# A change to a kernel

A Trainium2 kernel in raw Bass. Each change is traced through the code before it is run; then its result is given, and at the end why.

## The inputs

The reference program's inputs, by name, type and shape:

~~~text
x: float32 [1, 48, 128, 128]
L0_conv_qkv_w: float32 [144, 48]
L0_conv_dw_w: float32 [144, 1, 3, 3]
L0_conv_proj_w: float32 [48, 48]
L0_conv_temperature: float32 [1, 1, 1]
L1_conv_w_in: float32 [288, 48]
L1_conv_w_dw: float32 [288, 1, 3, 3]
L1_conv_fft_mask: float32 [288, 1, 1, 8, 5]
L1_conv_w_out: float32 [48, 144]
L2_conv_A_log: float32 [192, 192]
L2_conv_D_param: float32 [192]
L2_conv_W_B: float32 [192, 192]
L2_conv_b_B: float32 [192]
L2_conv_W_C: float32 [192, 192]
L2_conv_b_C: float32 [192]
L2_conv_W_dt: float32 [192, 192]
L2_conv_b_dt: float32 [192]
L3_conv_w1_off: float32 [48, 48, 3, 3]
L3_conv_b1_off: float32 [48]
L3_conv_w2_off: float32 [4, 48, 1, 1]
L3_conv_b2_off: float32 [4]
L3_conv_w1_mod: float32 [48, 48, 3, 3]
L3_conv_b1_mod: float32 [48]
L3_conv_w2_mod: float32 [48, 48, 1, 1]
L3_conv_b2_mod: float32 [48]
~~~

## The kernel

This version passes the check below. Parts that the changes do not touch are left out, as marked.

~~~python
import numpy as np
from contextlib import ExitStack
import concourse.bass as bass
from concourse import mybir
F32 = mybir.dt.float32
BF16 = mybir.dt.bfloat16
F16 = mybir.dt.float16
I32 = mybir.dt.int32
U32 = mybir.dt.uint32
ALU = mybir.AluOpType
ACT = mybir.ActivationFunctionType
AX = mybir.AxisListType
ds = bass.ds
# ... lines 14 to 21 left out
BLK = 512
P = 128
# ... lines 24 to 26 left out
    def sb(self, name, shape, dt=F32):
        return self.ctx.enter_context(self.nc.sbuf_tensor(f"{self.tag}_{name}", shape, dt))
# ... lines 29 to 121 left out
def wait_past(eng, sem, value):
    if not isinstance(value, int) or value > 0:
        eng.wait_ge(sem, value)
# ... lines 125 to 130 left out
        rows = x_split[0:SPAN, ds((row0 + dy) * W, 4 * W)].rearrange("c (r w) -> c r w", w=W)
        o0, o1 = max(0, -dx), W - max(0, dx)
        for half in range(2):
# ... lines 134 to 145 left out
QUADS = KQUARTER // KT
UNITS = 2 * QUADS
# ... lines 148 to 165 left out
        ln = Names(nc, layer, "a")
# ... lines 167 to 194 left out
        scale = n.sb("scale", [P, 2 * C + 8])
# ... lines 196 to 199 left out
        loaded, proj_loaded, cleared, padded, prepared = (n.sem(s) for s in (
            "loaded", "proj_loaded", "cleared", "padded", "prepared"))
# ... lines 202 to 352 left out
def conv3x3_pair(nc, psum, w_split, x_split, x_pair, rows0, signal):
# ... lines 354 to 356 left out
    for k, (half, dy, dx, source) in enumerate(steps):
        o0, o1 = max(0, -dx), W - max(0, dx)
        for b, row0 in enumerate(rows0):
            ins = nc.tensor.matmul(out[b][:, :, o0:o1], w_split[half][:, 3 * (dy + 1) + dx + 1, :],
# ... lines 361 to 363 left out
def project_qkv(nc, image, norm, out_w, halves, values, x_split, x_pair, qk_split, v_split, ones, most):
    with ExitStack() as ctx:
# ... lines 366 to 369 left out
        unit = n.sb("unit", [SPAN, BLK])
# ... lines 371 to 378 left out
        cleared, x_high, lowered_dve, lowered_act, x_low = (n.sem(s) for s in (
            "cleared", "x_high", "lowered_dve", "lowered_act", "x_low"))
        qk_conv, v_conv, squared, norms, rooted, inverse, unit_ready, hi_ready, lo_ready = (n.sem(s) for s in (
# ... lines 382 to 514 left out
        def _(act):
            def split_high(k):
                nc.scalar.activation(x_split[LO, QUARTERS[k]], image[HI, QUARTERS[k]], ACT.Identity, bias=shift,
                                     scale=rstd).then_inc(x_high, 1)
            def lower(k):
                nc.scalar.activation(image[LO, QUARTERS[k]], image[HI, QUARTERS[k]], ACT.Identity, bias=shift,
                                     scale=rstd).then_inc(lowered_act, 1)
# ... lines 522 to 550 left out
def attend(nc, image, halves, values, out_scale, bound, temp, stats):
    with ExitStack() as ctx:
# ... lines 553 to 565 left out
        sums = n.ps("sums", [P, 2, BLK])
# ... lines 567 to 576 left out
        def load_rows(eng, dst, r, src, signal):
            p0 = r * GROUP
            eng.dma_start(dst[p0:p0 + GROUP, 0:CHUNKS - 1, :],
                          src[0:full].rearrange("(j p) q -> p j q", p=GROUP)).then_inc(signal, 16)
            eng.dma_start(dst[p0:p0 + tail, CHUNKS - 1, :], src[full:full + tail]).then_inc(signal, 16)
# ... lines 582 to 628 left out
        def _(pe):
            def score(n):
                b, g, slot = n // QUADS, n % QUADS, n // QUADS % 2
                if g == 0:
                    pe.wait_ge(q_loaded[slot], 128 * (b // 2 + 1))
# ... lines 634 to 645 left out
            def weigh_high(u):
                b, g, slot = u // UNITS, u % UNITS, u // UNITS % 2
# ... lines 648 to 655 left out
            def weigh_low(u):
                g, slot = u % UNITS, u // UNITS % 2
# ... lines 658 to 671 left out
        def _(act):
# ... lines 673 to 679 left out
            for u in range(ALL_UNITS):
                act.wait_ge(scores_ready, u + 1)
                wait_past(act, used, u + 1 - RING)
                nc.scalar.activation(prob[:, u % RING, :], scores[:, u % SLOTS_S, :], ACT.Exp, bias=bound[:, 0:1],
                                     scale=temp[:, 0:1]).then_inc(prob_ready, 1)
# ... lines 685 to 734 left out
PATCH = 8
HALF = PATCH // 2
# ... lines 737 to 740 left out
SLAB = PATCH + 2
# ... lines 742 to 750 left out
def patch_filter_layer(nc, image, gmean, norm, sems, ident, d, stats, kept_image, kept):
    with ExitStack() as ctx:
# ... lines 753 to 776 left out
        loaded, masks_loaded, dwa_loaded, cleared, made = (n.sem(s) for s in (
            "loaded", "masks_loaded", "dwa_loaded", "cleared", "made"))
        staged, turned, turned_copied, spectrum, spectrum_copied, mixed, masked, inverted, placed, halo = (
            n.sem(s) for s in ("staged", "turned", "turned_copied", "spectrum", "spectrum_copied", "mixed", "masked",
# ... lines 781 to 785 left out
        def load_masks(sp):
            for dst, src in ((mask[0:64, :], d["mask"]), (mask[64:P, :], d["mask"]), (mask2[0:64, :], d["mask_mirror"]),
                             (mask2[64:P, :], d["mask_mirror"])):
                sp.dma_start(dst, src).then_inc(masks_loaded, 16)
# ... lines 790 to 804 left out
        def make_diagonals(act):
            act.wait_ge(dwa_loaded, 16)
            for t in range(TAPS):
                nc.scalar.activation(diag[:, t, :], ident[:, :], ACT.Copy, scale=dwa[:, t:t + 1]).then_inc(made, 1)
# ... lines 809 to 836 left out
        def _(pe):
            def depthwise(k, ph, taps):
                for t in taps:
# ... lines 840 to 843 left out
                    for out, row0, nrow in ((ps_d, 0, HALF), (ps_m, HALF, PE_ROWS - HALF)):
                        src = slab_a[:, ph, t // 3 + row0:t // 3 + row0 + nrow, t % 3:t % 3 + W]
# ... lines 846 to 858 left out
            def transform(r, hf, ph, conv, out):
# ... lines 860 to 878 left out
                for t in range(4):
                    wait_past(pe, masked, q * 4 + max(0, t - 1))
                    nc.tensor.matmul(ps_y[:, t % 2, 0:MIX], spec[:, t, :], w_in[:, :], start=True,
                                     stop=True).then_inc(mixed, 1)
                for b, c0 in ((0, 0), (1, P)):
                    use = hf * 3 + b
                    wait_past(pe, placed, q * 3 + b - 1)
                    for t in range(4):
                        if b == 0:
                            pe.wait_ge(masked, q * 4 + t + 1)
# ... lines 889 to 921 left out
        def _(act):
            def stage(r, hf):
                q = r * 2 + hf
                wait_past(act, turned, q)
                src = image[HI, ds(r * (PATCH * W) + W, PATCH * W)].rearrange(
                    "c (y p x) -> c p y x", y=PATCH, x=PATCH)[:, 8 * hf:8 * hf + 8]
                dst = staged_x.rearrange("c (p y x) -> c p y x", y=PATCH, x=PATCH)
                nc.scalar.activation(dst, src, ACT.Identity, bias=norm[HI, 1:2], scale=norm[HI, 0:1]).then_inc(staged, 1)
# ... lines 930 to 940 left out
            def place(r, hf, ph, b):
# ... lines 942 to 945 left out
                if b < 2:
                    slab = (slab_a, slab_b)[b]
                    dst = slab[:, ph, 2:SLAB, columns].rearrange("c y (p x) -> c y p x", x=PATCH)
                    src = ps_i[:, use % 2, :].rearrange("c (p y x) -> c y p x", y=PATCH, x=PATCH)
                else:
                    dst = slab_c[:, ph, 2:HALF + 2, columns].rearrange("c y (p x) -> c y p x", x=PATCH)
                    src = ps_i[0:SPAN, use % 2, 0:BLK // 2].rearrange("c (p y x) -> c y p x", y=HALF, x=PATCH)
                nc.scalar.copy(dst, src).then_inc(placed, 1)
# ... lines 954 to 1023 left out
        def _(dve):
            def tap(sem, acc, slab, w, k, t, ph, row0, nrow):
                if t > 0:
                    dve.wait_ge(sem, k * TAPS + t)
                src = slab[:, ph, row0 + t // 3:row0 + t // 3 + nrow, t % 3:t % 3 + W]
                out = acc[:, ph, 0:nrow, :]
                if t == 0:
                    ins = nc.vector.tensor_scalar(out, src, w[:, t:t + 1], None, ALU.mult)
                else:
                    ins = nc.vector.scalar_tensor_tensor(out=out, in0=src, scalar=w[:, t:t + 1], in1=out,
                                                         op0=ALU.mult, op1=ALU.add)
                ins.then_inc(sem, 1)
# ... lines 1036 to 1067 left out
            def count(j):
                dve.wait_ge(added, j + 2)
                nc.vector.bn_stats(stats[HI, ds(j, 1), :].rearrange("c a b -> c (a b)"),
                                   image[HI, ds(j * BLK + W, BLK)]).then_inc(counted, 1)
            def mix(r, hf):
                q = r * 2 + hf
                for t in range(4):
# ... lines 1075 to 1077 left out
                    nc.vector.tensor_tensor(ym[:, t, :], ps_y[:, t % 2, 0:MIX], mask[:, :], ALU.mult).then_inc(masked, 1)
# ... lines 1079 to 1129 left out
D = C * WIN * WIN
D1 = D - P
NT = H // WIN
L = NT * NT
HALF_D = D // 2
GD = 6
NG = D // GD
CH = 1024
# ... lines 1138 to 1145 stand in the diff
SIGMOID_1 = float(1.0 / (1.0 + np.exp(-1.0)))
def scan_layer(nc, image, gmean, norm, sems, ident, d, stats, kept_image, kept):
    parts = nc.dram_tensor("parts", [D, 2, 3, L], BF16, kind="Internal").ap()
    y_rows = nc.dram_tensor("y_rows", [D, L], F32, kind="Internal").ap()
# ... lines 1150 to 1156 stand in the diff
    return y_rows, skip_rows, kept_image, returned
def project_tokens(nc, image, gmean, norm, sems, d, b_c, parts, skip_rows, kept, stats):
    with ExitStack() as ctx:
        n = Names(nc, ctx, "t")
        w_bc = n.sb("w_bc", [SPAN, WIN, 4, P])
        w_dt = n.sb("w_dt", [SPAN, WIN, D])
        w_u = n.sb("w_u", [SPAN, WIN, D])
        bias_bc = n.sb("bias_bc", [P, 4])
# ... lines 1165 to 1169 left out
        first = n.sb("first", [HALF_D, 2, BLK])
# ... lines 1171 to 1173 left out
        both = n.sb("both", [HALF_D, 2, BLK])
        rest = n.sb("rest", [HALF_D, 2, 2, BLK])
        part = n.sb("part", [HALF_D, 2, 3, 2, BLK], BF16)
        names = ("loaded", "cleared", "paired_dve", "paired_act", "dt_ready", "u_ready", "bc_ready", "bc_copied",
                 "absolute", "exponential", "logarithm", "softened", "positive", "softplus", "delta_u", "skipped",
                 "split", "low_split", "skip_stored", "part_stored0", "part_stored1")
        (loaded, cleared, paired_dve, paired_act, dt_ready, u_ready, bc_ready, bc_copied,
         absolute, exponential, logarithm, softened, positive, softplus, delta_u, skipped,
         split, low_split, skip_stored, part_stored0, part_stored1) = (n.sem(s) for s in names)
        part_stored = [part_stored0, part_stored1]
        nblk = L // BLK
        nload = 9
        def load_weights(sp):
            for dst, src in ((bias_bc[:, :], d["b_bc"]), (bias_dt[:, :], d["b_dt"]), (skip_w[:, :], d["skip"])):
                sp.dma_start(dst, src).then_inc(loaded, 16)
            sp.wait_ge(cleared, 3)
            for dst, src in ((w_bc, d["w_bc"]), (w_dt, d["w_dt"]), (w_u, d["w_pick"])):
                for rows, places in ((LO, slice(0, WIN)), (HI, slice(WIN, 2 * WIN))):
                    sp.dma_start(dst[rows], src[:, places]).then_inc(loaded, 16)
            sp.wait_ge(kept, 16 * 2 * NPR)
            sp.wait_ge(loaded, 16 * nload)
# ... lines 1195 to 1203 stand in the diff
            pool.wait_ge(cleared, 7)
        group_norm(nc, "gn2", image, gmean, norm, sems, False, beside_sync=load_weights, beside_pool=clear,
                   stats_ready=stats)
        ps_b = n.ps("ps_b", [P, 4, BLK])
        ps_dt = n.ps("ps_dt", [HALF_D, 2, BLK])
        ps_u = n.ps("ps_u", [HALF_D, 2, BLK])
        block = ctx.enter_context(nc.Block())
# ... lines 1211 to 1214 left out
        def _(sp):
            def tokens(i):
                for half in range(2):
                    rows = slice(half * HALF_D, (half + 1) * HALF_D)
                    sp.wait_ge(skipped, i * 2 + half + 1)
                    sp.nop(nofuse=True)
                    sp.dma_start(skip_rows[rows, ds(i * BLK, BLK)], skip[:, :]).then_inc(skip_stored, 16)
                    for k in range(3):
                        if k < 2:
                            sp.wait_ge(split, i * 6 + half * 3 + (1, 3)[k])
# ... lines 1225 to 1227 left out
                        sp.dma_start(parts[rows, :, k, ds(i * BLK, BLK)], part[:, half, k, :, :]).then_inc(
# ... lines 1229 to 1235 left out
        def _(pool):
            def low_parts(i):
                for half in range(2):
                    nlow = i * 4 + half * 2
                    pool.wait_ge(split, i * 6 + half * 3 + 3)
# ... lines 1241 to 1248 left out
        def _(pe):
            def project(out, w, i):
                for b in range(WIN):
                    rows = image[0:SPAN, ds(i * (16 * W) + W, 16 * W)].rearrange(
# ... lines 1253 to 1256 left out
            def deltas(i, first=False):
                for half in range(2):
# ... lines 1259 to 1261 left out
                    f = slice(half * HALF_D, (half + 1) * HALF_D)
                    project(ps_dt[:, half, :], lambda b: w_dt[:, b, f], i).then_inc(dt_ready, 1)
            def inputs(i, first=False):
                for half in range(2):
                    if not first:
                        pe.wait_ge(skipped, (i - 1) * 2 + half + 1)
                    pe.nop(nofuse=True)
                    f = slice(half * HALF_D, (half + 1) * HALF_D)
                    project(ps_u[:, half, :], lambda b: w_u[:, b, f], i).then_inc(u_ready, 1)
# ... lines 1271 to 1277 stand in the diff
            pe.wait_ge(paired_act, 1)
            deltas(0, True)
            stats(0, True)
            pe.wait_ge(paired_dve, 5)
            pe.wait_ge(paired_act, 3)
            deltas(1)
            inputs(0, True)
# ... lines 1285 to 1291 left out
        def _(act):
            def first_absolute(i):
                act.wait_ge(dt_ready, i * 2 + 2)
                wait_past(act, softened, i * 2)
                for half in range(2):
                    nc.scalar.activation(first[:, half, :], ps_dt[:, half, :], ACT.Abs,
                                         bias=bias_dt[:, half:half + 1]).then_inc(absolute, 1)
            def second_absolute(j):
                act.wait_ge(softened, j * 2 + 2)
                wait_past(act, softplus, j * 2)
                for half in range(2):
                    nc.scalar.activation(second[:, half, :], once[:, half, :], ACT.Abs,
                                         bias=bias_two[:, half:half + 1]).then_inc(absolute, 1)
            def exponentials(i, levels):
                for level, t in levels:
                    act.wait_ge(absolute, i * 4 + level * 2 + 2)
                    nc.scalar.activation(t[:, :, :], t[:, :, :], ACT.Exp, scale=-1.0).then_inc(exponential, 1)
            def logarithms(i, levels):
                for level, t in levels:
                    act.wait_ge(exponential, i * 2 + level + 1)
                    nc.scalar.activation(t[:, :, :], t[:, :, :], ACT.Ln, bias=1.0).then_inc(logarithm, 1)
            def copy_stats(i, ks):
# ... lines 1314 to 1326 stand in the diff
                first_absolute(i)
                exponentials(i, levels)
                copy_stats(i, (0, 1))
                logarithms(i, levels)
                copy_stats(i, (2, 3))
            act.sem_inc(absolute, 2)
            act.sem_inc(exponential, 1)
            act.sem_inc(logarithm, 1)
            for k in (0, 2, 3):
                nc.scalar.activation(rows_of(HI, k, 1), rows_of(HI, k, 1), ACT.Identity, bias=norm[HI, 1:2],
                                     scale=norm[HI, 0:1]).then_inc(paired_act, 1)
# ... lines 1338 to 1349 left out
        def _(dve):
# ... lines 1351 to 1363 left out
            def finish(j):
                for half in range(2):
# ... lines 1366 to 1369 left out
                    wait_past(dve, split, nsplit)
# ... lines 1371 to 1376 left out
                    nc.vector.tensor_scalar(skip[:, :], ps_u[:, half, :], skip_w[:, half:half + 1], SIGMOID_1,
# ... lines 1378 to 1380 left out
                    nc.vector.tensor_copy(part[:, half, 0, :, :], both[:, :, :]).then_inc(split, 1)
                    dve.wait_ge(split, nsplit + 1)
                    wait_past(dve, low_split, j * 4 + half * 2 - 2)
                    nc.vector.tensor_tensor(rest[:, half, :, :], both[:, :, :], part[:, half, 0, :, :],
                                            ALU.subtract).then_inc(split, 1)
                    dve.wait_ge(split, nsplit + 2)
                    nc.vector.tensor_copy(part[:, half, 1, :, :], rest[:, half, :, :]).then_inc(split, 1)
# ... lines 1388 to 1391 left out
            for k, part_k, a in ((1, LO, 0), (1, HI, 1), (2, LO, 0), (3, LO, 0)):
                pair(part_k, k, a)
# ... lines 1394 to 1399 left out
                soften(i)
                finish(i - 1)
                rectify(i)
            finish(nblk - 1)
def scan(nc, image, d, b_c, parts, y_rows, kept_image, returned):
    with ExitStack() as ctx:
        n = Names(nc, ctx, "h")
# ... lines 1407 to 1421 stand in the diff
        y = n.ps("y", [P, BLK])
        picked = n.ps("picked", [P, BLK])
# ... lines 1424 to 1432 stand in the diff
            def _(sp):
                for dst, src in ((decay[:, :], d["a_log"]), (spread_f, d["spread"]), (diagonal[:, :], d["diagonal"]),
                                 (pick[:, :], d["pick"])):
                    sp.dma_start(dst, src).then_inc(loaded, 16)
                sp.wait_ge(loaded, 64)
            @block.scalar
# ... lines 1439 to 1442 left out
            def _(dve):
# ... lines 1444 to 1446 left out
                nc.vector.memset(picked[:, :], 0.0).then_inc(negated, 1)
# ... lines 1448 to 1454 left out
        halves = [slice(h * BLK, (h + 1) * BLK) for h in range(CH // BLK)]
        @block.sync
        def _(sp):
            def load(g, c):
                wait_past(sp, delta_ready, g * STEPS + SLOTS * (c - 1))
                wait_past(sp, du_ready, g * STEPS + SLOTS * (c - 1))
                sp.nop(nofuse=True)
                src = parts[ds(g * GD, GD), :, :, c * CH:(c + 1) * CH].rearrange("f a p l -> (f a p) l")
                sp.dma_start(rows[0:ROWS_G, c % 2, :], src).then_inc(rows_loaded[c % 2], 16)
# ... lines 1464 to 1474 stand in the diff
                        load(g, c)
                    if c >= 2:
                        for half in range(2):
                            store(g, c - 2, half)
                    elif not first:
                        for half in range(2):
                            store(g - 1, NCH + c - 2, half)
            load(0, 0)
            load(0, 1)
            group(0, first=True)
            with sp.Fori(1, NG) as g:
                group(g)
            for c in range(NCH - 2, NCH):
# ... lines 1488 to 1494 stand in the diff
                s, c, slot = g * STEPS + k, k // SLOTS % NCH, k % SLOTS
                if slot == 0:
                    pe.wait_ge(rows_loaded[c % 2], (g * (NCH // 2) + k // SLOTS // 2 + 1) * 16)
                wait_past(pe, state_ready, s - 1)
                for cols in halves:
                    last = nc.tensor.matmul(keep[:, k % 2, cols], spread[:, 0, slot, :], rows[:, c % 2, cols],
                                            start=True, stop=True)
                last.then_inc(delta_ready, 1)
            def delta_u(g, k):
                s, c, slot = g * STEPS + k, k // SLOTS % NCH, k % SLOTS
                if slot == 0:
                    pe.wait_ge(rows_loaded[c % 2], (g * (NCH // 2) + k // SLOTS // 2 + 1) * 16)
                wait_past(pe, du_copied, s)
                for cols in halves:
# ... lines 1509 to 1561 stand in the diff
                s = g * STEPS + k
                act.wait_ge(du_ready, s + 1)
                wait_past(act, drive_ready, s - 2)
                nc.scalar.copy(du_sb[k % 3], du[:, :]).then_inc(du_copied, 1)
            def exponential(g, k):
                s = g * STEPS + k
                act.wait_ge(delta_ready, s + 1)
                nc.scalar.activation(keep[:, k % 2, :], keep[:, k % 2, :], ACT.Exp,
# ... lines 1570 to 1578 stand in the diff
                        copy_du(g, k + 2)
                    if not last or k + 1 < STEPS:
                        exponential(g, k + 1)
                    c, slot = k // SLOTS, k % SLOTS
                    if slot in (5, 8) and not (first and c == 0):
                        gy, cy = (g, c - 1) if c else (g - 1, NCH - 1)
                        copy_y(gy, cy, (slot - 5) // 3)
# ... lines 1586 to 1588 left out
            for g in range(NG):
                group(g, first=g == 0, last=g == NG - 1)
            act.wait_ge(state_ready, NG * STEPS)
            act.wait_ge(unit_ready, (NG * NCH - 1) * UNITS_Y)
            for k in range(2):
                px = slice(k * NPIX // 4, (k + 1) * NPIX // 4)
                act.dma_start(image[HI, W + px.start:W + px.stop], kept_image[:, px]).then_inc(returned[k], 16)
            for half in range(2):
                copy_y(NG - 1, NCH - 1, half)
        @block.vector
        def _(dve):
            def recur(g, k):
                s, c, slot = g * STEPS + k, k // SLOTS, k % SLOTS
                if slot == 0:
                    wait_past(dve, unit_ready, (g * NCH + c - 1) * UNITS_Y)
                dve.wait_ge(drive_ready, s + 1)
                dve.wait_ge(keep_ready, s + 1)
                initial = 0.0 if c == 0 else state[1 - c % 2][:, slot, CH - 1:CH]
                nc.vector.tensor_tensor_scan(out=state[c % 2][:, slot, :], data0=keep[:, k % 2, :],
# ... lines 1608 to 1624 stand in the diff
                    recur(g, k)
            for g in range(NG):
                group(g, first=g == 0)
            for slot in range(SLOTS):
                slot_extract(NG, 0, slot)
        @block.gpsimd
        def _(pool):
            def group(g):
                for k in range(STEPS):
                    s, c, slot = g * STEPS + k, k // SLOTS, k % SLOTS
                    pool.wait_ge(du_copied, s + 1)
                    wait_past(pool, state_ready, s - 2)
                    b = b_c[0 if slot < GD else 1]
                    nc.gpsimd.tensor_tensor(drive[k % 3], du_sb[k % 3], b[:, c * CH:(c + 1) * CH],
                                            ALU.mult).then_inc(drive_ready, 1)
            for g in range(NG):
# ... lines 1641 to 1662 left out
NTILE, PER = L // P, 4
NSUM = NTILE // PER
def box_layer(nc, image, gmean, norm, sems, ident, d, stats, out, y_rows, skip_rows, kept_image, returned):
    cells = nc.dram_tensor("cells", [NPIX, PAIR_ROW], F32, kind="Internal").ap()
    with ExitStack() as ctx:
# ... lines 1668 to 1674 left out
        b1 = n.sb("b1", [SPAN, 1])
# ... lines 1676 to 1682 left out
        columns, running, down = table_part[:, 0], table_part[:, 1], table_part[:, 2:4]
# ... lines 1684 to 1697 left out
        (cleared, loaded, absolute, made, summed, weights_made, rows_scaled, weights_split) = (n.sem(name) for name in (
            "cleared", "loaded", "absolute", "made", "summed", "weights_made", "rows_scaled", "weights_split"))
# ... lines 1700 to 1708 left out
        weighed, reduced, divided, turned, added, stored = (n.sem(name) for name in (
            "weighed", "reduced", "divided", "turned", "added", "stored"))
        pads = (slice(0, W), slice((1 + H) * W, (2 + H) * W))
        with ExitStack() as joining, nc.Block() as block:
# ... lines 1713 to 1726 left out
            def _(sp):
# ... lines 1728 to 1734 left out
                for dst, src in ((w1[:, :, LO], d["w1_off"]), (w1[:, :, HI], d["w1_mod"]), (b1[LO, :], d["b1_off"]),
# ... lines 1736 to 1739 left out
                    sp.dma_start(dst, src).then_inc(loaded, 16)
# ... lines 1741 to 1745 left out
            def _(pool):
# ... lines 1747 to 1752 left out
                def make(ins):
                    ins.then_inc(made, 1)
# ... lines 1755 to 1783 left out
            def _(pe):
                for k in range(NTILE):
# ... lines 1786 to 1790 left out
                    for place in range(4):
                        src = y_in[:, g % 2, k % PER, :].rearrange("p (c q) -> p q c", q=4)[:, place]
# ... lines 1793 to 1801 left out
            def _(dve):
# ... lines 1803 to 1808 left out
                for k in range(NTILE):
# ... lines 1810 to 1812 left out
                    for a in range(WIN):
                        px = image[HI, W + k * 4 * W:W + (k + 1) * 4 * W].rearrange(
                            "c (y a x b) -> c a y x b", a=WIN, b=WIN, x=NT)[:, a]
                        src = turned_y[:, k % 4, 2 * a:2 * a + 2, :].rearrange("c b (y x) -> c y x b", x=NT)
                        nc.vector.tensor_tensor(px, src, px, ALU.add).then_inc(y_added, 1)
# ... lines 1818 to 1830 left out
        def split_weights(pool):
            inv = row_scale[:, SPAN:2 * SPAN]
            nc.gpsimd.tensor_tensor(w1, w1, inv.unsqueeze(1).broadcast_to([C, 9, SPAN]), ALU.mult).then_inc(weights_made, 1)
# ... lines 1834 to 1848 left out
        def _(sp):
# ... lines 1850 to 1854 left out
            for i in range(NGROUP):
                sp.wait_ge(added, i + 1)
                sp.dma_start(out[:, i * BLK:(i + 1) * BLK], image[HI, i * BLK + W:(i + 1) * BLK + W]).then_inc(stored, 16)
            sp.wait_ge(stored, 16 * NGROUP)
# ... lines 1859 to 1943 left out
        def _(act):
            def split_high(k):
                nc.scalar.activation(x_split[LO, quarters[k]], image[HI, quarters[k]], ACT.Identity, bias=norm[HI, 1:2],
                                     scale=norm[HI, 0:1]).then_inc(x_high, 1)
            def lower(k):
                nc.scalar.activation(image[LO, quarters[k]], image[HI, quarters[k]], ACT.Identity, bias=norm[HI, 1:2],
                                     scale=norm[HI, 0:1]).then_inc(lower_act, 1)
            def activate(i):
                act.wait_ge(convolved, i + 1)
                wait_past(act, headed, i - 1)
                nc.scalar.activation(act1[:, i % 2, :], ps_c[:, i % 2, :], ACT.Gelu, bias=b1[:, 0:1],
                                     scale=back[:, 0:1]).then_inc(activated, 1)
# ... lines 1956 to 1969 left out
            for split in w_split:
                nc.scalar.copy(split[HI, :, :], split[LO, :, :]).then_inc(weights_split, 1)
# ... lines 1972 to 1994 left out
        def _(dve):
# ... lines 1996 to 2025 left out
            def row(y):
# ... lines 2027 to 2029 left out
                nc.vector.tensor_tensor(prod[:, :, :], got[:, s, :].rearrange("p (k c) -> p k c", c=C),
                                        weight[:, y, :].unsqueeze(2).broadcast_to([P, 16, C]), ALU.mult).then_inc(weighed, 1)
# ... lines 2032 to 2088 left out
class Boxes:
# ... lines 2090 to 2102 left out
        self.part = n.sb("x_part", [P, r, 2, 2, 2])
        self.area = n.sb("x_area", [P, H])
    def then(self, ins):
        self.count += 1
        ins.then_inc(self.step, 1)
# ... lines 2108 to 2112 left out
        rows = slice(y0, y1)
# ... lines 2114 to 2139 left out
    def weights(self, y0, y1):
        nc, then, r = self.nc, self.then, y1 - y0
        edge, pos, cell, fraction, part, size = (self.edge[:, 0:r], self.pos[:, 0:r], self.cell[:, 0:r], self.above[:, 0:r],
                                                 self.part[:, 0:r], self.size[:, 0:r])
        rows = slice(y0, y1)
# ... lines 2145 to 2152 left out
        for ey in range(2):
            for dy in range(2):
                dst = self.weight[:, rows, 8 * ey:8 * ey + 8].rearrange("p y (e b s) -> p y e b s", b=2, s=2)
# ... lines 2156 to 2161 left out
    def scales(self, p):
        rows = slice(p * PIECE_Y, (p + 1) * PIECE_Y)
# ... lines 2164 to 2166 left out
        self.then(tt(scales, scales, self.area[:, rows].unsqueeze(2).broadcast_to([P, PIECE_Y, C]), ALU.mult))
        self.then(self.nc.vector.reciprocal(scales, scales))
def real_fourier(m=PATCH):
    half = m // 2
# ... lines 2171 to 2173 left out
    y, x = np.meshgrid(np.arange(m), np.arange(m), indexing="ij")
    rows, freqs = [], []
    for ky, kx in pairs:
        a = 2 * np.pi * (ky * y + kx * x) / m
        rows += [np.cos(a).ravel() * np.sqrt(2) / m, np.sin(a).ravel() * np.sqrt(2) / m]
        freqs += [(ky, kx)] * 2
    for ky, kx in alone:
        rows.append(np.cos(2 * np.pi * (ky * y + kx * x) / m).ravel() / m)
        freqs.append((ky, kx))
    return np.array(rows), freqs
def constants():
    basis, _ = real_fourier()
    two = np.zeros((P, P))
    two[0:64, 0:64] = two[64:P, 64:P] = basis
    pixel = (np.arange(W, dtype=np.float32) + np.float32(0.5)) / np.float32(W) * np.float32(2) - np.float32(1)
    group = np.zeros((SPAN, SPAN), np.float32)
    group[64:, 64:] = np.kron(np.eye(C // 3), np.full((3, 3), 1 / 3))
    spread = np.zeros((GD, 2, 3, 2, SLOTS, P), np.float32)
    for f in range(GD):
        low, columns = (f, slice(0, HALF_K)) if f < GD // 2 else (f - GD // 2, slice(HALF_K, P))
        for kind in range(2):
            spread[f, kind, :, kind, f, :] = 1
            spread[f, kind, :, kind, GD + low, columns] = 1
# ... lines 2197 to 2203 stand in the diff
            pick[c, place, c, place] = 1
    pick = pick.reshape(C, 4, D)
    return {
        "gmean": group,
        "ident": np.eye(P, dtype=np.float32),
# ... lines 2209 to 2215 stand in the diff
        "fourier_fwd": np.ascontiguousarray(two.T).astype(np.float32),
    }
def mix_order(a, axis):
    a = np.moveaxis(a, axis, -1)
    out = np.zeros(a.shape[:-1] + (MIX,), a.dtype)
    out[..., 0:P] = a[..., 0:P]
    out[..., P:2 * P] = a[..., HID:HID + P]
# ... lines 2223 to 2225 left out
def host_layout(i):
    f = np.ascontiguousarray
# ... lines 2228 to 2232 left out
    def tiles(w):
        return np.stack([w[..., 0:P], np.concatenate([w[..., P:D]] * 2, -1)], -2)
    a = i["L2_conv_A_log"]
    first = a[:, 0:P].reshape(NG, GD, P)
    last = a[:, P:D].reshape(NG, 2, GD // 2, D1).transpose(0, 2, 1, 3).reshape(NG, GD // 2, P)
    a_log = np.concatenate([first, last], 1).reshape(NG * SLOTS, P).T
# ... lines 2239 to 2288 left out
        rows = scan_layer(nc, image, gmean, norm, sems, ident, d, stats, kept_image, kept)
# ... lines 2290 to 2301 left out
~~~

## The check

Each version is built for the chip and then run in the instruction-level simulator with its race detector on. The run must end, and the outputs must be finite and agree with the reference within bounds. A version can fail by a data race, a semaphore race, a deadlock, NaN or inf, wrong values, a read of memory that it has not written, or a refusal by the build. The simulator fills memory that was never written with NaN and refuses most reads of bytes that still belong to an earlier tile.

## Change 1, to the kernel above

~~~diff
--- before.py
+++ after.py
@@ -1138,8 +1138,12 @@
 NCH = L // CH
 SLOTS = GD + GD // 2
 STEPS = SLOTS * NCH
-TB = 32
+TB = 16
 UNIT = GD * TB
+HALF_UNITS = 4
+PAIRS = BLK // (2 * TB)
+PADDED = PAIRS * 3 * TB
+SECTIONS = BLK // (HALF_UNITS * TB)
 UNITS_Y = CH // P
 ROWS_G = GD * 2 * 3
 HALF_K = P // 2
@@ -1150,7 +1154,7 @@
     skip_rows = nc.dram_tensor("skip_rows", [D, L], F32, kind="Internal").ap()
     with ExitStack() as layer:
         ln = Names(nc, layer, "s")
-        b_c = [ln.sb(name, [P, L]) for name in ("b0", "b1", "c0", "c_even", "c_odd")]
+        b_c = [ln.sb(name, [P, L]) for name in ("b0", "b1")] + [ln.sb(name, [P, L // BLK, PADDED]) for name in ("c0", "c1")]
         project_tokens(nc, image, gmean, norm, sems, d, b_c, parts, skip_rows, kept, stats)
         returned = [ln.sem(f"returned{k}") for k in range(4)]
         scan(nc, image, d, b_c, parts, y_rows, kept_image, returned)
@@ -1195,9 +1199,10 @@
         def clear(pool):
             for t in (w_bc[:, :, :, :], w_dt[:, :, :], w_u[:, :, :]):
                 nc.gpsimd.memset(t, 0.0).then_inc(cleared, 1)
-            for k, t in enumerate((b_c[3][HALF_K:P, :], b_c[4][0:HALF_K, :])):
+            for k, t in enumerate((b_c[2], b_c[3])):
                 pool.wait_ge(cleared, 3 + k)
-                nc.gpsimd.memset(t, 0.0).then_inc(cleared, 1)
+                gaps = t[:, :, :].rearrange("p h (j e t) -> p (h j) e t", e=3, t=TB)[:, :, 1, :]
+                nc.gpsimd.memset(gaps, 0.0).then_inc(cleared, 1)
             pool.wait_ge(loaded, 16 * nload)
             nc.gpsimd.tensor_scalar(bias_neg[:, :], bias_dt[:, :], -1.0, None, ALU.mult).then_inc(cleared, 1)
             nc.gpsimd.tensor_scalar(bias_two[:, :], bias_dt[:, :], 2.0, None, ALU.mult).then_inc(cleared, 1)
@@ -1271,7 +1276,7 @@
             def stats(i, first=False):
                 for k in range(4):
                     if not first:
-                        pe.wait_ge(bc_copied, (i - 1) * 5 + (1, 2, 3, 5)[k])
+                        pe.wait_ge(bc_copied, (i - 1) * 4 + k + 1)
                     pe.nop(nofuse=True)
                     project(ps_b[:, k, :], lambda b: w_bc[:, b, k, :], i).then_inc(bc_ready, 1)
             pe.wait_ge(paired_dve, 1)
@@ -1314,13 +1319,13 @@
                 for k in ks:
                     act.wait_ge(bc_ready, i * 4 + k + 1)
                     act.nop(nofuse=True)
-                    if k < 3:
-                        nc.scalar.activation(b_c[k][:, ds(i * BLK, BLK)], ps_b[:, k, :], ACT.Identity,
-                                             bias=bias_bc[:, k:k + 1]).then_inc(bc_copied, 1)
+                    dst, src = b_c[k], ps_b[:, k, :]
+                    if k < 2:
+                        dst = dst[:, ds(i * BLK, BLK)]
                     else:
-                        for to, part_k in ((3, slice(0, HALF_K)), (4, slice(HALF_K, P))):
-                            nc.scalar.activation(b_c[to][part_k, ds(i * BLK, BLK)], ps_b[part_k, k, :], ACT.Identity,
-                                                 bias=bias_bc[part_k, k:k + 1]).then_inc(bc_copied, 1)
+                        dst = dst[:, ds(i, 1), :].rearrange("p h (j e t) -> p (h j) e t", e=3, t=TB)[:, :, 0:3:2, :]
+                        src = src.rearrange("p (e j t) -> p j e t", e=2, t=TB)
+                    nc.scalar.activation(dst, src, ACT.Identity, bias=bias_bc[:, k:k + 1]).then_inc(bc_copied, 1)
             levels = ((0, second), (1, first))
             def step(i):
                 second_absolute(i - 1)
@@ -1407,15 +1412,15 @@
         decay = n.sb("decay", [P, NG * SLOTS])
         spread = n.sb("spread", [P, 2, SLOTS, P], BF16)
         diagonal = n.sb("diagonal", [P, TB])
-        pick = n.sb("pick", [P, 4])
+        pick = n.sb("pick", [P, SECTIONS])
         rows = n.sb("rows", [P, 2, CH], BF16)
         state_odd = n.sb("state_odd", [P, SLOTS, CH])
-        y_sb = n.sb("y_sb", [P, 2, UNIT])
+        y_sb = n.sb("y_sb", [P, HALF_UNITS * UNIT])
         room = [image[:, W + k * CH:W + (k + 1) * CH] for k in range(NPIX // CH)]
         state_even = image[:, W:W + SLOTS * CH].rearrange("p (s t) -> p s t", t=CH)
         state = [state_even, state_odd[:, :, :]]
         drive, du_sb = room[SLOTS:SLOTS + 3], room[SLOTS + 3:SLOTS + 6]
-        masked = [room[SLOTS + 6][:, k * 2 * UNIT:(k + 1) * 2 * UNIT] for k in range(2)]
+        masked = [room[SLOTS + 6][:, k * HALF_UNITS * UNIT:(k + 1) * HALF_UNITS * UNIT] for k in range(2)]
         spread_f = state_odd[0:ROWS_G, 0:2 * SLOTS * P // CH + 1, :].rearrange("p s t -> p (s t)")[:, 0:2 * SLOTS * P]
         keep = n.ps("keep", [P, 2, CH])
         du = n.ps("du", [P, CH])
@@ -1424,9 +1429,9 @@
         loaded, decayed, negated = n.sem("loaded"), n.sem("decayed"), n.sem("negated")
         y_stored = [n.sem("y_stored0"), n.sem("y_stored1")]
         rows_loaded = [n.sem("rows_loaded0"), n.sem("rows_loaded1")]
-        names = ("delta_ready", "du_ready", "du_copied", "keep_ready", "drive_ready", "state_ready", "unit_ready",
+        names = ("delta_ready", "du_ready", "du_copied", "keep_ready", "drive_ready", "state_ready", "unit_lower", "unit_ready",
                  "extracted", "selected", "y_copied")
-        (delta_ready, du_ready, du_copied, keep_ready, drive_ready, state_ready, unit_ready, extracted, selected,
+        (delta_ready, du_ready, du_copied, keep_ready, drive_ready, state_ready, unit_lower, unit_ready, extracted, selected,
          y_copied) = (n.sem(s) for s in names)
         with nc.Block() as block:
             @block.sync
@@ -1464,11 +1469,10 @@
             def store(g, c, half):
                 sp.wait_ge(y_copied, (g * NCH + c) * 2 + half + 1)
                 sp.nop(nofuse=True)
-                for q in range(4):
-                    t0 = c * CH + half * BLK + q * P
-                    dst = y_rows[ds(g * GD, GD), t0:t0 + P].rearrange("f (b t) -> b f t", t=TB)
-                    sp.dma_start(dst, y_sb[32 * q:32 * q + 4, half, :].rearrange(
-                        "b (f t) -> b f t", t=TB)).then_inc(y_stored[half], 16)
+                t0, run = c * CH + half * BLK, HALF_UNITS * TB
+                dst = y_rows[ds(g * GD, GD), t0:t0 + BLK].rearrange("f (r x) -> r f x", x=run)
+                src = y_sb[32 * half:32 * half + SECTIONS, :].rearrange("r (f x) -> r f x", x=run)
+                sp.dma_start(dst, src).then_inc(y_stored[half], 16)
             def group(g, first=False):
                 for c in range(NCH):
                     if not (first and c < 2):
@@ -1488,7 +1492,7 @@
                 for half in range(2):
                     store(NG - 1, c, half)
             for stored in y_stored:
-                sp.wait_ge(stored, NG * NCH * 64)
+                sp.wait_ge(stored, NG * NCH * 16)
         @block.tensor
         def _(pe):
             def delta(g, k):
@@ -1509,53 +1513,72 @@
                     last = nc.tensor.matmul(du[:, cols], spread[:, 1, slot, :], rows[:, c % 2, cols],
                                             start=True, stop=True)
                 last.then_inc(du_ready, 1)
-            def unit(g, c, q):
-                h = state[c % 2]
-                w = (g * NCH + c) * UNITS_Y + q
+            def products(g, c, q, stat, k, e, last):
+                h, half, u = state[c % 2], q // HALF_UNITS, q % HALF_UNITS
+                half_d = GD // 2
+                if stat == 2:
+                    d0, d1, s0 = 0, GD, 0
+                else:
+                    d0, d1, s0 = (half_d, GD, GD) if last else (0, half_d, GD)
+                for tb in range(4):
+                    t0 = half * BLK + (e * 4 + tb) * HALF_UNITS * TB + u * TB
+                    col = (tb * HALF_UNITS + u) * 3 * TB + e * TB
+                    out = y[tb * 2 * TB:(tb + 1) * 2 * TB, u * UNIT + d0 * TB:u * UNIT + d1 * TB]
+                    ins = nc.tensor.matmul(out.rearrange("p (f t) -> p f t", t=TB), b_c[stat][k, c * 2 + half, col:col + 2 * TB],
+                                           h[k, s0:s0 + d1 - d0, t0:t0 + TB], start=stat == 2 and e == 0, stop=last and e == 1)
+                return ins
+            def unit_low(g, c, q):
                 if q == 0:
                     pe.wait_ge(state_ready, (g * NCH + c + 1) * SLOTS)
-                if q % 2 == 0:
-                    wait_past(pe, extracted, (g * NCH + c) * (UNITS_Y // 2) + q // 2)
-                half_d = GD // 2
-                for stat, d0, d1, s0 in ((2, 0, GD, 0), (3, 0, half_d, GD), (4, half_d, GD, GD)):
-                    for tb in range(4):
-                        t0 = q * P + tb * TB
-                        part = slice(tb * TB, (tb + 1) * TB)
-                        out = y[part, (q % 2) * UNIT + d0 * TB:(q % 2) * UNIT + d1 * TB].rearrange("p (f t) -> p f t", t=TB)
-                        last = nc.tensor.matmul(out, b_c[stat][:, c * CH + t0:c * CH + t0 + TB],
-                                                h[:, s0:s0 + d1 - d0, t0:t0 + TB], start=stat == 2, stop=stat == 4)
-                last.then_inc(unit_ready, 1)
+                if q % HALF_UNITS == 0:
+                    wait_past(pe, extracted, (g * NCH + c) * 2 + q // HALF_UNITS)
+                for e in range(2):
+                    products(g, c, q, 2, slice(0, P), e, False)
+                wait_past(pe, unit_ready, (g * NCH + c) * UNITS_Y + q)
+                for e in range(2):
+                    ins = products(g, c, q, 3, slice(0, HALF_K), e, False)
+                ins.then_inc(unit_lower, 1)
+            def unit_high(g, c, q):
+                pe.wait_ge(unit_lower, (g * NCH + c) * UNITS_Y + q + 1)
+                for e in range(2):
+                    ins = products(g, c, q, 3, slice(HALF_K, P), e, True)
+                ins.then_inc(unit_ready, 1)
             def select(g, c, i):
-                e = (g * NCH + c) * (UNITS_Y // 2) + i
+                e = (g * NCH + c) * 2 + i
                 pe.wait_ge(extracted, e + 1)
-                if i % 2 == 0:
-                    wait_past(pe, y_copied, (g * NCH + c) * 2 + i // 2)
-                for j in range(2):
-                    q = (2 * i + j) % 4
-                    last = nc.tensor.matmul(picked[32 * q:32 * q + 4, 0:UNIT], pick[:, :],
-                                            masked[i % 2][:, j * UNIT:(j + 1) * UNIT], start=True, stop=True)
-                last.then_inc(selected, 1)
-            def slot_steps(g, c, k, first=False):
-                if not (first and c == 0):
-                    gy, cy = (g, c - 1) if c else (g - 1, NCH - 1)
-                    if k % 2 == 0 and k >= 2:
-                        select(gy, cy, k // 2 - 1)
-                    if k < UNITS_Y:
-                        unit(gy, cy, k)
+                wait_past(pe, y_copied, e - 1)
+                nc.tensor.matmul(picked[32 * i:32 * i + SECTIONS, 0:HALF_UNITS * UNIT], pick[:, :], masked[i],
+                                 start=True, stop=True).then_inc(selected, 1)
+            def behind(g, c, first=False):
+                if first and c == 0:
+                    return None
+                return (g, c - 1) if c else (g - 1, NCH - 1)
+            def slot_low(g, c, k, first=False):
+                gc = behind(g, c, first)
+                if gc and k < UNITS_Y:
+                    unit_low(*gc, k)
+            def slot_high(g, c, k, first=False):
+                gc = behind(g, c, first)
+                if gc and k < UNITS_Y:
+                    unit_high(*gc, k)
+                if gc and k % HALF_UNITS == 0 and k:
+                    select(*gc, k // HALF_UNITS - 1)
             def group(g, first=False, last=False):
                 for k in range(STEPS):
                     if not last or k + 2 < STEPS:
                         delta_u(g, k + 2)
+                    slot_low(g, k // SLOTS, k % SLOTS, first)
                     if not last or k + 1 < STEPS:
                         delta(g, k + 1)
-                    slot_steps(g, k // SLOTS, k % SLOTS, first)
+                    slot_high(g, k // SLOTS, k % SLOTS, first)
             delta_u(0, 0)
             delta(0, 0)
             delta_u(0, 1)
             for g in range(NG):
                 group(g, first=g == 0, last=g == NG - 1)
             for k in range(SLOTS):
-                slot_steps(NG, 0, k)
+                slot_low(NG, 0, k)
+                slot_high(NG, 0, k)
         @block.scalar
         def _(act):
             def copy_du(g, k):
@@ -1570,9 +1593,12 @@
                                      scale=decay[:, ds(g * SLOTS + k // STEPS * SLOTS + k % SLOTS, 1)]).then_inc(keep_ready, 1)
             def copy_y(g, c, half):
                 m = (g * NCH + c) * 2 + half
-                act.wait_ge(selected, 2 * m + 2)
-                wait_past(act, y_stored[half], (g * NCH + c) * 64)
-                nc.scalar.activation(y_sb[:, half, :], picked[:, 0:UNIT], ACT.Copy, scale=SIGMOID_1).then_inc(y_copied, 1)
+                act.wait_ge(selected, m + 1)
+                wait_past(act, y_stored[half], (g * NCH + c) * 16)
+                rows = slice(32 * half, 32 * half + SECTIONS)
+                nc.scalar.activation(y_sb[rows, :].rearrange("r (f u t) -> r u f t", u=HALF_UNITS, t=TB),
+                                     picked[rows, 0:HALF_UNITS * UNIT].rearrange("r (u f t) -> r u f t", f=GD, t=TB),
+                                     ACT.Copy, scale=SIGMOID_1).then_inc(y_copied, 1)
             def group(g, first=False, last=False):
                 for k in range(STEPS):
                     if not last or k + 2 < STEPS:
@@ -1608,17 +1634,18 @@
                                              data1=drive[k % 3], initial=initial, op0=ALU.mult,
                                              op1=ALU.add).then_inc(state_ready, 1)
             def extract(g, c, i):
-                e = (g * NCH + c) * (UNITS_Y // 2) + i
-                dve.wait_ge(unit_ready, (g * NCH + c) * UNITS_Y + 2 * i + 2)
+                e = (g * NCH + c) * 2 + i
+                dve.wait_ge(unit_ready, (g * NCH + c) * UNITS_Y + (i + 1) * HALF_UNITS)
                 wait_past(dve, selected, e - 1)
                 split = "p (f t) -> p f t"
-                nc.vector.tensor_tensor(masked[i % 2].rearrange(split, t=TB), y[:, 0:2 * UNIT].rearrange(split, t=TB),
-                                        diagonal[:, :].unsqueeze(1).broadcast_to([P, 2 * GD, TB]),
+                nc.vector.tensor_tensor(masked[i].rearrange(split, t=TB),
+                                        y[:, 0:HALF_UNITS * UNIT].rearrange(split, t=TB),
+                                        diagonal[:, :].unsqueeze(1).broadcast_to([P, HALF_UNITS * GD, TB]),
                                         ALU.mult).then_inc(extracted, 1)
             def slot_extract(g, c, slot, first=False):
-                if slot % 2 == 0 and slot >= 2 and not (first and c == 0):
+                if slot % HALF_UNITS == 0 and slot and not (first and c == 0):
                     gy, cy = (g, c - 1) if c else (g - 1, NCH - 1)
-                    extract(gy, cy, slot // 2 - 1)
+                    extract(gy, cy, slot // HALF_UNITS - 1)
             def group(g, first=False):
                 for k in range(STEPS):
                     slot_extract(g, k // SLOTS, k % SLOTS, first)
@@ -2197,7 +2224,8 @@
     spread = spread.reshape(ROWS_G, 2 * SLOTS * P)
     place_in_block = np.arange(P)
     diagonal = (place_in_block[:, None] % TB == np.arange(TB)[None, :]).astype(np.float32)
-    block_of = (place_in_block[:, None] // TB == np.arange(4)[None, :]).astype(np.float32)
+    section = place_in_block // TB % 2 * 4 + place_in_block // (2 * TB)
+    section_of = (section[:, None] == np.arange(SECTIONS)[None, :]).astype(np.float32)
     pick = np.zeros((C, 4, C, 4), np.float32)
     for c in range(C):
         for place in range(4):
@@ -2209,7 +2237,7 @@
         "fourier_inv": (two / 2).astype(np.float32),
         "spread": spread,
         "diagonal": diagonal,
-        "pick": block_of,
+        "pick": section_of,
         "w_pick": pick,
         "triangle": np.ascontiguousarray(np.stack([np.triu(np.ones((P, P), np.float32), -k) for k in range(2)], 1)),
         "centre": np.ascontiguousarray(np.stack(np.broadcast_arrays(pixel[:, None], pixel[None, :]), -1)),
~~~

### Trace

1. The hunks in order.
   - Constants: TB 32→16, UNIT becomes GD*TB = 96. New are HALF_UNITS = 4, PAIRS, PADDED and SECTIONS.
   - `b_c`: five [P, L] tensors become two [P, L] and two [P, L//BLK, PADDED].
   - `clear`: zeroes the gaps of the padded tensors, on `cleared`.
   - PE `stats` and ACT `copy_stats`: `bc_copied` counts 4 per block, with new destination views.
   - Scan buffers: `pick` [P, SECTIONS], `y_sb` [P, 4*UNIT], `masked` views, new semaphore `unit_lower`.
   - `store`: one DMA per half, and the final wait is NG*NCH*16.
   - PE: `unit` is split into `unit_low` and `unit_high`, `select` runs per half, and the order in `group` changes.
   - ACT `copy_y`, DVE `extract` and `slot_extract`: counts per half.
   - Host: `section_of` replaces `block_of`.

2. Sizes. With C = 48 and WIN = 2, D = 192, `D1 = D - P` = 64, NG = 32. A block of 16 image rows yields 512 tokens, so W = 128, L = 4096, NCH = 4, SLOTS = 9 and UNITS_Y = 8. Then PAIRS = 16, PADDED = 768, SECTIONS = 8.

3. Space. Old `b_c`: 5*16384 = 81920 bytes per partition. New: 2*16384 + 2*8*768*4 = 81920. `y_sb` was 2*192*4 = 1536 and is 384*4 = 1536. `diagonal` loses 64 bytes, `pick` gains 16. `masked` still takes 2*384 columns of `room[15]`. No growth.

4. Are all padded columns written before a read? Each pair is 48 columns: e=0 values, gap, e=1 values. `clear` writes index 1 of e=3, and `(h j)` merges cleanly because 768 = 16*48. `copy_stats` writes `0:3:2`, thus indices 0 and 2. With one `h` picked, both views are [P, 16, 2, 16], so ACT gets three free dims. Increments on `cleared` remain 3, then 4 and 5, then the two bias ops to 7, matching `pool.wait_ge(cleared, 7)`. Closed.

5. `bc_copied`: ACT increments once per k, 4 per block. PE waits `(i - 1) * 4 + k + 1`, so for i=1, k=3 it needs 4, the copy of bank k=3 in block 0. Closed for the printed waits.

6. Do products pair the right times? `src` is `(e j t)`, so column time is e*256 + j*16 + t. The matmul takes j = tb*4+u and `t0 = half*512 + (e*4+tb)*64 + u*16`, which is half*512 + e*256 + j*16. Stationary columns for e=0 are [values, gap] and for e=1 [gap, values], 32 wide. For tb=3, u=3, e=1 the range is 15*48+16 = 736 to 768, inside PADDED. Output rows 0..15 of a quadrant get e=0 plus zeros, rows 16..31 get e=1. Closed.

7. Accumulation flags. `start=stat == 2 and e == 0` writes all 96 columns of unit u in each quadrant. e=1 adds, then stat 3 adds to columns 0..47 from partitions 0..63 and to 48..95 from 64..127. That agrees with `spread`, which puts low channels f in `slice(0, HALF_K)` and f+3 in `slice(HALF_K, P)`. Could the next unit's start clear bits still needed? `unit_low(q+1)` is issued after `unit_high(q)` on PE, and MATMULs complete in program order; the Trainium skill's PSUM page says `first_mm` clears bits, not data. Finished units keep their sums.

8. Row tiles. K=64 at partition 0 and K=64 at 64 are different row tiles writing one bank, which the skill's PSUM page says software must keep apart. `unit_high` waits `unit_lower >= X*8+q+1`, incremented by the last low matmul. The next low products wait `unit_ready >= X*8+q`, the previous high ones. Between them, stat 2 uses K=128 and occupies both row groups, so it cannot sit beside a half tile in a disjoint row group. The waits cover both disjoint pairs. Operands start at matching partitions 0 or 64, outputs at 32*tb with M=32. Closed as far as the rule is stated.

9. Bank `y` against DVE. DVE reads after `unit_ready >= X*8 + (i+1)*4`. PE starts unit q=4 only after `extracted >= 2X+1`, and the next chunk's q=0 after 2(X+1). No PE write overlaps the read.

10. Can the new PE order stop? At slot 0 `unit_low` waits `state_ready` at s, before `delta(k+1)`. That delta waits the same value, s. Step s-1 needs the delta issued at iteration s-2 and its du one earlier; both are out. At slot 4 PE waits for extract 0, which DVE performs before `recur` slot 4; it needs units 0..3, issued through slot 3, and recur through slot 3, whose delta came at iteration 2. At slot 8 extract 1 needs unit 7, from PE slot 7. `recur` at slot 0 of chunk X waits (X-1)*8 units, finished during chunk X-1. No cycle.

11. `masked[i]` and `picked`. Extract e waits `selected >= e-1`, so select e-2, the last reader of that buffer, is done. Select e waits `y_copied >= e-1`, so copy e-2, same rows, is done. What of copy e-1? It reads the other half's rows, 32*(1-i), in the same bank. In steady state later exponentials on ACT, followed by recur and extract, order it. In the tail no such chain is left, so PE may write rows 0..7 while ACT reads 32..39. These are different quadrants, and the PSUM page reports different quadrants of one bank measured clean. The has-written region is per quadrant too. Not a conflict by that rule.

12. ACT `copy_y` waits `selected >= m+1`: copy m reads select m. It reads 8 rows of 384 columns `(u f t)` and writes `(f u t)`, then increments `y_copied`. Reuse of its `y_sb` rows waits `y_stored[half] >= X*16`; one 16-increment DMA per chunk matches. The final 128*16 agrees.

13. Selection and store. Row p = tb*32+e*16+t' has section e*4+tb, exactly `place // TB % 2 * 4 + place // (2 * TB)`. Stored time r*64 + u*16 + t matches step 6. Source and destination are both [8, 6, 64]; the source's partitions come from dim 0. The diagonal picks p%16 == t. Values agree.

14. Return of the image. `unit_ready >= 127*8` still implies chunk 126's reads of `state_even` finished, and the DMAs cover columns up to 8192 only. The return of the other quarters, which hold `masked`, stands in lines left out. The totals of `selected` and `extracted` fell from 512 to 256, so an unseen wait on an old total would matter; no printed line has one.

15. Weighing. No failure follows from the printed lines. The riskiest accesses are the half-K products into one bank, closed by `pe.wait_ge(unit_lower, ...)` and `wait_past(pe, unit_ready, ...)`, and the tail overlap in `picked`, closed by the quadrant rule. A pass is forecast, with the omitted waits of step 14 as residue.

Verdict before the run: it passes the check (chance of passing: 77 in 100).

### Result

The version passed the check. It also gave the right result on a Trainium2 chip.

## Why change 1 passed

A near version failed with a data race:

~~~text
PsumBankConflict: PSUM bank conflict (core 0): PE WRITE(h_y) and the earlier PE WRITE(h_y) both use PSUM bank 6, partitions 0-31, and nothing orders them: the earlier instruction is PE instruction #35337 and engine PE is only synchronized with PE instructions through #35330. PSUM collision: two Tensor Engine matmuls from different row tiles (stationary operands at SBUF partitions 64 and 0, tiling mode 64x32) write the same PSUM bank quadrant (partitions 0-31 and 0-31) without ordering. The PE array runs different row tiles of one tiling mode concurrently; on trn2 this is NRT error 1004 (PSUM_COLLISION) at 4 or more fp32 columns per matmul and silently wrong sums at 1-2 columns.
[cut]
~~~

From that version to this one:

~~~diff
--- before.py
+++ after.py
@@ -1535,4 +1535,5 @@
                 for e in range(2):
                     products(g, c, q, 2, slice(0, P), e, False)
+                wait_past(pe, unit_ready, (g * NCH + c) * UNITS_Y + q)
                 for e in range(2):
                     ins = products(g, c, q, 3, slice(0, HALF_K), e, False)
~~~

The change drops the zero-filled full-height operands: the old `unit` used `b_c[stat][:, ...]` on all 128 partitions, so it had one row tile. Now stat 3 uses `slice(0, HALF_K)` and `slice(HALF_K, P)`, row tiles at partitions 0 and 64. Both write the same quadrants of the bank of `y`.

The deciding rule stands in the message and on the Trainium skill's PSUM page: different row tiles of one tiling mode must not write one bank quadrant at once, and software must order them. Program order on PE does not do that.

There are two junctions. Low to high inside a unit is ordered by `pe.wait_ge(unit_lower, (g * NCH + c) * UNITS_Y + q + 1)`. High of unit q-1 to low of unit q is ordered by `wait_past(pe, unit_ready, (g * NCH + c) * UNITS_Y + q)`. With X chunks done, `unit_ready` reaches 8X+q exactly when unit q-1's last high matmul completes.

The near version lacks only that second wait. Its message names two PE writes to `h_y`, bank 6, partitions 0-31, stationary operands at 64 and 0, with PE instruction #35337 unordered and synchronization only through #35330. That is likely the previous unit's high product against the next low product. The disjoint columns of the two units do not help, since the rule goes by bank and quadrant.

The trace in hindsight. The forecast was right. Step 8 decided it: it names both junctions and the wait that closes each, and the near run confirms that the second is needed.

Step 8's claim that stat 2 with K=128 cannot sit beside a half tile was an inference; the simulator and the chip run raised no fault there. Step 11's overlap in `picked`, in different quadrants, rested on the measured quadrant rule and drew no report. Step 14 left the return of the last quarters and unseen waits on old totals to left-out lines; the pass shows no failure from them in this run.

To carry over. When a full-height matmul is split into products at stationary partitions 0 and 64, of one tiling mode, that write one PSUM bank quadrant, check for a completion wait or an explicit drain at every change between these two row tiles, including from the last product of one unit to the first half-height product of the next, even if their columns differ.
